# Evacuation of the attention sums from PSUM moved from the Scalar engine to the Vector engine

A Trainium2 kernel in raw Bass, reviewed for correctness before it was run.

## The reference

~~~python
import numpy as np
import jax
import jax.numpy as jnp
def _softmax(x, axis=-1):
    return jax.nn.softmax(x, axis=axis)
def _gelu(x):
    return jax.nn.gelu(x, approximate=True)
def _silu(x):
    return jax.nn.silu(x)
def _sigmoid(x):
    return jax.nn.sigmoid(x)
def _layernorm(x, axis=-1, eps=1e-05):
    m = jnp.mean(x, axis=axis, keepdims=True)
    v = jnp.var(x, axis=axis, keepdims=True)
    return (x - m) / jnp.sqrt(v + eps)
def _scatter_add(tgt, idx, src, axis=0):
    return tgt.at[idx].add(src)
def _segment_sum(src, seg, n):
    return jax.ops.segment_sum(src, seg, n)
kernel_name = 'mk_seq_postln_d2_jaxref_r8_2391ac'
def setup_inputs(seed: int=0):
    np.random.seed(seed)
    _w = jnp.asarray
    def _L0_attn_setup():
        import jax, jax.numpy as jnp
        import numpy as np
        B, N, C, H = (2, 256, 128, 16)
        D = C // H
        EPS = 1e-12
        def l2norm(t):
            n = jnp.linalg.norm(t, axis=-1, keepdims=True)
            return t / jnp.maximum(n, EPS)
        key = jax.random.key(seed)
        k1, k2, k3 = jax.random.split(key, 3)
        x = jax.random.normal(k1, (B, N, C), dtype=jnp.float32)
        qkv_w = jax.random.normal(k2, (3 * C, C), dtype=jnp.float32) * (1.0 / np.sqrt(C))
        temperature = jnp.ones((H, 1, 1), dtype=jnp.float32)
        proj_w = jax.random.normal(k3, (C, C), dtype=jnp.float32) * (1.0 / np.sqrt(C))
        proj_b = jnp.zeros((C,), dtype=jnp.float32)
        return {'x': x, 'qkv_w': qkv_w, 'temperature': temperature, 'proj_w': proj_w, 'proj_b': proj_b}
    _L0_attn_in = _L0_attn_setup()
    def _L0_ffn_setup():
        import jax, jax.numpy as jnp
        import numpy as np
        B, S, IN, OUT = (4, 1024, 128, 128)
        EPS = 1e-06
        def _xla_quantized_matmul(x2d, weight_q, weight_scale):
            amax = jnp.max(jnp.abs(x2d), axis=-1, keepdims=True)
            x_scale = jnp.maximum(amax, EPS) / 127.0
            x_q = jnp.clip(jnp.round(x2d / x_scale), -128, 127).astype(jnp.int8)
            acc = jax.lax.dot_general(x_q, weight_q, (((1,), (1,)), ((), ())), preferred_element_type=jnp.int32)
            return acc.astype(jnp.float32) * x_scale * weight_scale[None, :]
        key = jax.random.key(seed)
        k1, k2, k3, k4 = jax.random.split(key, 4)
        x = jax.random.normal(k1, (B, S, IN), dtype=jnp.float32)
        weight_q = jax.random.randint(k2, (OUT, IN), -128, 128, dtype=jnp.int32).astype(jnp.int8)
        weight_scale = jax.random.uniform(k3, (OUT,), dtype=jnp.float32, minval=0.001, maxval=0.01)
        bias = jax.random.normal(k4, (OUT,), dtype=jnp.float32) * 0.01
        return {'x': x, 'weight_q': weight_q, 'weight_scale': weight_scale, 'bias': bias}
    _L0_ffn_in = _L0_ffn_setup()
    def _L1_attn_setup():
        import math
        import jax, jax.numpy as jnp
        import numpy as np
        DIM = 128
        N_HEADS = 16
        HEAD_DIM = DIM // N_HEADS
        SEQ_LEN = 256
        BASE = 10000.0
        EPS = 1e-05
        def rope_cache(seq_len, dim):
            pos = jnp.arange(seq_len, dtype=jnp.float32)[:, None]
            di = jnp.arange(0, dim, 2, dtype=jnp.float32) / dim
            theta = pos * jnp.exp(-di * math.log(BASE))
            cos = jnp.repeat(jnp.cos(theta), 2, axis=1)
            sin = jnp.repeat(jnp.sin(theta), 2, axis=1)
            return (cos, sin)
        def rotate_half(x):
            x1 = x[..., ::2]
            x2 = x[..., 1::2]
            return jnp.concatenate((-x2, x1), axis=-1)
        def layernorm(x, gamma, beta):
            mu = jnp.mean(x, axis=-1, keepdims=True)
            var = jnp.var(x, axis=-1, keepdims=True)
            return (x - mu) * jax.lax.rsqrt(var + EPS) * gamma + beta
        key = jax.random.key(seed)
        ks = jax.random.split(key, 7)
        s = 1.0 / math.sqrt(DIM)
        return {'x': jax.random.normal(ks[0], (2, SEQ_LEN, DIM), dtype=jnp.float32), 'Wq': jax.random.normal(ks[1], (DIM, DIM), dtype=jnp.float32) * s, 'Wk': jax.random.normal(ks[2], (DIM, DIM), dtype=jnp.float32) * s, 'Wv': jax.random.normal(ks[3], (DIM, DIM), dtype=jnp.float32) * s, 'q_gamma': jnp.ones((HEAD_DIM,), jnp.float32), 'q_beta': jnp.zeros((HEAD_DIM,), jnp.float32), 'k_gamma': jnp.ones((HEAD_DIM,), jnp.float32), 'k_beta': jnp.zeros((HEAD_DIM,), jnp.float32), 'Wo': jax.random.normal(ks[4], (DIM, DIM), dtype=jnp.float32) * s, 'bo': jnp.zeros((DIM,), jnp.float32)}
    _L1_attn_in = _L1_attn_setup()
    def _L1_ffn_setup():
        import jax, jax.numpy as jnp
        import numpy as np
        DIM = 128
        HIDDEN = 384
        SCALE = 1.0 / 127.0
        def _dequant(w_int, dtype):
            return w_int.astype(dtype) * jnp.asarray(SCALE, dtype)
        key = jax.random.key(seed)
        k_x, k_g, k_u, k_d = jax.random.split(key, 4)
        x = jax.random.normal(k_x, (4, 256, DIM), dtype=jnp.float32)
        w_gate = jax.random.randint(k_g, (HIDDEN, DIM), -127, 128, dtype=jnp.int32)
        w_up = jax.random.randint(k_u, (HIDDEN, DIM), -127, 128, dtype=jnp.int32)
        w_down = jax.random.randint(k_d, (DIM, HIDDEN), -127, 128, dtype=jnp.int32)
        return {'x': x, 'w_gate': w_gate, 'w_up': w_up, 'w_down': w_down}
    _L1_ffn_in = _L1_ffn_setup()
    _d = {'L0_attn_x': _L0_attn_in['x'], 'L0_attn_qkv_w': _L0_attn_in['qkv_w'], 'L0_attn_temperature': _L0_attn_in['temperature'], 'L0_attn_proj_w': _L0_attn_in['proj_w'], 'L0_attn_proj_b': _L0_attn_in['proj_b'], 'L0_ffn_weight_q': _L0_ffn_in['weight_q'], 'L0_ffn_weight_scale': _L0_ffn_in['weight_scale'], 'L0_ffn_bias': _L0_ffn_in['bias'], 'L1_attn_Wq': _L1_attn_in['Wq'], 'L1_attn_Wk': _L1_attn_in['Wk'], 'L1_attn_Wv': _L1_attn_in['Wv'], 'L1_attn_q_gamma': _L1_attn_in['q_gamma'], 'L1_attn_q_beta': _L1_attn_in['q_beta'], 'L1_attn_k_gamma': _L1_attn_in['k_gamma'], 'L1_attn_k_beta': _L1_attn_in['k_beta'], 'L1_attn_Wo': _L1_attn_in['Wo'], 'L1_attn_bo': _L1_attn_in['bo'], 'L1_ffn_w_gate': _L1_ffn_in['w_gate'], 'L1_ffn_w_up': _L1_ffn_in['w_up'], 'L1_ffn_w_down': _L1_ffn_in['w_down']}
    _x0 = _d['L0_attn_x']
    _d['L0_attn_x'] = jax.random.normal(jax.random.fold_in(jax.random.key(seed), 1), (4, 1024, 128), dtype=_x0.dtype)
    del _x0
    return _d
def reference(L0_attn_x, L0_attn_qkv_w, L0_attn_temperature, L0_attn_proj_w, L0_attn_proj_b, L0_ffn_weight_q, L0_ffn_weight_scale, L0_ffn_bias, L1_attn_Wq, L1_attn_Wk, L1_attn_Wv, L1_attn_q_gamma, L1_attn_q_beta, L1_attn_k_gamma, L1_attn_k_beta, L1_attn_Wo, L1_attn_bo, L1_ffn_w_gate, L1_ffn_w_up, L1_ffn_w_down):
    def _L0_attn_ref(x, qkv_w, temperature, proj_w, proj_b):
        import jax, jax.numpy as jnp
        import numpy as np
        B, N, C, H = (2, 256, 128, 16)
        D = C // H
        EPS = 1e-12
        def l2norm(t):
            n = jnp.linalg.norm(t, axis=-1, keepdims=True)
            return t / jnp.maximum(n, EPS)
        b, n, c = x.shape
        qkv = jnp.einsum('bnc,fc->bnf', x, qkv_w)
        q, k, v = jnp.split(qkv, 3, axis=-1)
        q = l2norm(q)
        k = l2norm(k)
        q = q.reshape(b, n, H, D).transpose(0, 2, 1, 3)
        k = k.reshape(b, n, H, D).transpose(0, 2, 1, 3)
        v = v.reshape(b, n, H, D).transpose(0, 2, 1, 3)
        scale = 1.0 / np.sqrt(D)
        q = q * scale
        k = k * scale
        attn = jnp.einsum('bhnd,bhkd->bhnk', q, k)
        attn = attn / temperature
        attn = jax.nn.softmax(attn, axis=-1)
        out = jnp.einsum('bhnk,bhkd->bhnd', attn, v)
        out = out.transpose(0, 2, 1, 3).reshape(b, n, c)
        out = jnp.einsum('bnc,oc->bno', out, proj_w) + proj_b
        return out
    def _L0_ffn_ref(x, weight_q, weight_scale, bias):
        import jax, jax.numpy as jnp
        import numpy as np
        B, S, IN, OUT = (4, 1024, 128, 128)
        EPS = 1e-06
        def _xla_quantized_matmul(x2d, weight_q, weight_scale):
            amax = jnp.max(jnp.abs(x2d), axis=-1, keepdims=True)
            x_scale = jnp.maximum(amax, EPS) / 127.0
            x_q = jnp.clip(jnp.round(x2d / x_scale), -128, 127).astype(jnp.int8)
            acc = jax.lax.dot_general(x_q, weight_q, (((1,), (1,)), ((), ())), preferred_element_type=jnp.int32)
            return acc.astype(jnp.float32) * x_scale * weight_scale[None, :]
        orig_shape = x.shape
        x2d = x.reshape(-1, orig_shape[-1])
        out = _xla_quantized_matmul(x2d, weight_q, weight_scale)
        out = out.reshape(*orig_shape[:-1], out.shape[-1])
        out = out + bias
        return out
    def _L1_attn_ref(x, Wq, Wk, Wv, q_gamma, q_beta, k_gamma, k_beta, Wo, bo):
        import math
        import jax, jax.numpy as jnp
        import numpy as np
        DIM = 128
        N_HEADS = 16
        HEAD_DIM = DIM // N_HEADS
        SEQ_LEN = 256
        BASE = 10000.0
        EPS = 1e-05
        def rope_cache(seq_len, dim):
            pos = jnp.arange(seq_len, dtype=jnp.float32)[:, None]
            di = jnp.arange(0, dim, 2, dtype=jnp.float32) / dim
            theta = pos * jnp.exp(-di * math.log(BASE))
            cos = jnp.repeat(jnp.cos(theta), 2, axis=1)
            sin = jnp.repeat(jnp.sin(theta), 2, axis=1)
            return (cos, sin)
        def rotate_half(x):
            x1 = x[..., ::2]
            x2 = x[..., 1::2]
            return jnp.concatenate((-x2, x1), axis=-1)
        def layernorm(x, gamma, beta):
            mu = jnp.mean(x, axis=-1, keepdims=True)
            var = jnp.var(x, axis=-1, keepdims=True)
            return (x - mu) * jax.lax.rsqrt(var + EPS) * gamma + beta
        B, S, D = x.shape
        H, hd = (N_HEADS, HEAD_DIM)
        q = (x @ Wq.T).reshape(B, S, H, hd).transpose(0, 2, 1, 3)
        k = (x @ Wk.T).reshape(B, S, H, hd).transpose(0, 2, 1, 3)
        v = (x @ Wv.T).reshape(B, S, H, hd).transpose(0, 2, 1, 3)
        q = layernorm(q, q_gamma, q_beta)
        k = layernorm(k, k_gamma, k_beta)
        cos, sin = rope_cache(S, hd)
        cos = cos[None, None]
        sin = sin[None, None]
        q = q * cos + rotate_half(q) * sin
        k = k * cos + rotate_half(k) * sin
        scale = 1.0 / math.sqrt(hd)
        scores = scale * jnp.einsum('bhqd,bhkd->bhqk', q, k)
        mask = jnp.tril(jnp.ones((S, S), dtype=bool))
        scores = jnp.where(mask, scores, -jnp.inf)
        attn = jax.nn.softmax(scores, axis=-1)
        out = jnp.einsum('bhqk,bhkd->bhqd', attn, v)
        out = out.transpose(0, 2, 1, 3).reshape(B, S, D)
        return out @ Wo.T + bo
    def _L1_ffn_ref(x, w_gate, w_up, w_down):
        import jax, jax.numpy as jnp
        import numpy as np
        DIM = 128
        HIDDEN = 384
        SCALE = 1.0 / 127.0
        def _dequant(w_int, dtype):
            return w_int.astype(dtype) * jnp.asarray(SCALE, dtype)
        wg = _dequant(w_gate, x.dtype)
        wu = _dequant(w_up, x.dtype)
        wd = _dequant(w_down, x.dtype)
        gate = jnp.einsum('bsd,hd->bsh', x, wg)
        up = jnp.einsum('bsd,hd->bsh', x, wu)
        h = jax.nn.silu(gate) * up
        return jnp.einsum('bsh,dh->bsd', h, wd)
    x = L0_attn_x
    x = _layernorm(x + _L0_attn_ref(x, L0_attn_qkv_w, L0_attn_temperature, L0_attn_proj_w, L0_attn_proj_b), axis=-1)
    x = _layernorm(x + _L0_ffn_ref(x, L0_ffn_weight_q, L0_ffn_weight_scale, L0_ffn_bias), axis=-1)
    x = _layernorm(x + _L1_attn_ref(x, L1_attn_Wq, L1_attn_Wk, L1_attn_Wv, L1_attn_q_gamma, L1_attn_q_beta, L1_attn_k_gamma, L1_attn_k_beta, L1_attn_Wo, L1_attn_bo), axis=-1)
    x = _layernorm(x + _L1_ffn_ref(x, L1_ffn_w_gate, L1_ffn_w_up, L1_ffn_w_down), axis=-1)
    return x
_drawn_inputs = setup_inputs
def setup_inputs(seed=0):
    import zlib
    import numpy as np
    out = dict(_drawn_inputs(seed))
    spreads = {'L0_attn_temperature': (1.0, 0.6),
     'L0_attn_proj_b': (0.0, 0.1),
     'L1_attn_q_gamma': (1.0, 0.2),
     'L1_attn_q_beta': (0.0, 0.706),
     'L1_attn_k_gamma': (1.0, 0.6),
     'L1_attn_k_beta': (0.0, 0.695),
     'L1_attn_bo': (0.0, 0.1)}
    factors = {'L0_ffn_bias': 8.0}
    for name, (base, spread) in spreads.items():
        noise = np.random.default_rng([zlib.crc32(name.encode()), seed]).standard_normal(out[name].shape)
        drawn = base * np.exp(spread * noise) if base else spread * noise
        out[name] = jnp.asarray(drawn.astype(out[name].dtype))
    for name, factor in factors.items():
        out[name] = (out[name] * factor).astype(out[name].dtype)
    return out
~~~

## The kernel before

This version passed the check below.

Parts that the change does not touch are left out, as marked.

~~~python
from contextlib import ExitStack
import numpy as np
import concourse.bass as bass
from concourse import mybir
ALU = mybir.AluOpType
ACT = mybir.ActivationFunctionType
AX = mybir.AxisListType
F32 = mybir.dt.float32
BF16 = mybir.dt.bfloat16
I32 = mybir.dt.int32
I8 = mybir.dt.int8
P = 128
B, S, C = 4, 1024, 128
H, D = 16, 8
GH = 4
GB = H // GH
NG = B * GB
HR = P // GH
HALF = 512
NH2 = S // HALF
KT = S // P
TC = HALF // P
NCH = B * S // HALF
HID = 384
NJ = HID // P
PARTS = 3
PR = PARTS * D
KR = PARTS * PR
MR = KR + PARTS
SLOTS = 3
PS = 4
ACC, SIDE = 6, 7
LN_EPS = 1e-5
MAGIC = float(3 << 22)
RSQRT_SEED = 0x5F3759DF
BOUND = 60.0
NITER = NG // 2
def spans(causal):
    out = []
    for qh in range(NH2):
        for kt in range(KT):
            lo = max(kt * P - qh * HALF, 0) if causal else 0
            if lo < HALF:
                out.append((qh, kt, lo, HALF - lo, causal and kt * P >= qh * HALF))
    return out
WORK = (spans(False), spans(True))
NS = tuple(len(w) for w in WORK)
NM = tuple(2 * sum(x[4] for x in w) for w in WORK)
OWN_STEPS = {"prep": 18, "mid": 93, "last": 54}
def steps_before(layer, i):
    return i * (2 * NS[layer]) + (NITER * 2 * NS[0] if layer else 0)
AT_TURN = ((1, 10, 17, 27), (1, 5, 13, 17))
def turns(layer, first):
    return list(zip(AT_TURN[layer], (("turn", -1, 1), ("turn", 0, 0), ("turn", 0, 1), ("turn", 1, 0))))[first:]
PREP = [("prep", "qkv", t) for t in range(TC)] + [("prep", "qkT", 0), ("prep", "qkT", 1)]
MID = [("mid", "attnT", 0), ("mid", "proj", 0), ("mid", "xqT", 0), ("mid", "ffn", 0), ("mid", "normT", 0)] + \
      [("mid", "qkv", t) for t in range(TC)] + [("mid", "qkT", 0), ("mid", "qkT", 1)]
LAST = [("last", "attnT", 0), ("last", "proj", 0), ("last", "normT", 0)] + \
       [("last", w, j) for j in range(NJ) for w in ("gate", "up")] + [("last", "down", t) for t in range(TC)]
AT_PREP = [2, 5, 10, 13, 20, 21]
AT_MID = ([3, 4, 11, 12, 18, 19, 21, 22, 23, 29, 31], [2, 4, 8, 10, 14, 15, 16, 17, 18, 22, 23])
AT_LAST = [2, 3, 7, 8, 9, 10, 11, 12, 13, 17, 18, 19, 20]
def plan(layer, first, prep, mid, last):
    out = turns(layer, first)
    if prep:
        out += zip(AT_PREP, PREP)
    if mid:
        out += zip(AT_MID[layer], MID)
    if last:
        out += zip(AT_LAST, LAST)
    return sorted(out, key=lambda x: x[0])
def fills(stages):
    return sum(1 for _, what, k in stages if not (what == "down" and k < TC - 1))
SEGMENTS = [
    (0, 0, 1, 2, None, None), (0, 1, 2, 2, None, None), (0, 2, 6, 2, -2, None), (0, 6, 7, None, -2, None),
    (0, 7, 8, None, -2, None), (1, 0, 1, None, NITER - 2, None), (1, 1, 2, None, NITER - 2, None),
    (1, 2, 7, None, None, -2), (1, 7, 8, None, None, -2),
]
def segments():
    used = 2 * fills(PREP)
    for layer, i0, i1, prep, mid, last in SEGMENTS:
        p = plan(layer, layer == 0 and i0 == 0, prep is not None, mid is not None, last is not None)
        n = fills([x for _, x in p])
        yield layer, i0, i1, prep, mid, last, p, used, n
        used += n * (i1 - i0)
SIDE_BEFORE_END = max(used + n * (i1 - i0) for _, i0, i1, _, _, _, _, used, n in segments())
def each(eng, i0, i1, body):
    if i1 - i0 == 1:
        body(i0)
    else:
        with eng.Fori(i0, i1) as i:
            body(i)
class Chain:
    def __init__(self, eng, sem):
        self.eng, self.sem, self.n, self.base = eng, sem, 0, 0
    def step(self, ins):
        self.n += 1
        ins.then_inc(self.sem, 1)
        return self.n
    def need(self, n):
        self.eng.wait_ge(self.sem, self.base + n)
    def link(self, ins):
        self.need(self.step(ins))
def alone(eng, passed):
    eng.sem_inc(passed, 1)
def bc(ap, shape):
    return ap.to_broadcast(shape)
# ... lines 108 to 114 left out
def program(nc, a, ctx):
    sb = lambda n, s, d: ctx.enter_context(nc.sbuf_tensor(n, s, d))
    sem = lambda n: ctx.enter_context(nc.semaphore(n))
    parts_dram = nc.dram_tensor("parts_scratch", (2, B * H, PARTS, D, S), BF16, kind="Internal").ap()
    shift_dram = nc.dram_tensor("shift_scratch", (GH, PARTS, S), BF16, kind="Internal").ap()
# ... lines 120 to 138 left out
    v_st = sb("v_st", [P, 2, KT, GH, HR], F32)
    probs = sb("probs", [P, PS, 2, HALF], F32)
    oT = sb("oT", [P, NH2, HALF], F32)
    far = sb("far", [P, 2], I32)
    future = sb("future", [P, P], F32)
# ... lines 144 to 164 left out
    ps = ctx.enter_context(nc.psum_tensor("ps", [P, 8, HALF], F32))
    acc, side = ps[:, ACC, :], ps[:, SIDE, :]
    side_b = side.bitcast(BF16)[:, 0:HALF]
    def slot(k):
# ... lines 169 to 176 left out
    masked = sem("masked")
    sums_ready = sem("sums_ready")
    sums_copied = sem("sums_copied")
    sums_turned = sem("sums_turned")
    side_filled, side_read = sem("side_filled"), sem("side_read")
    x_in = sem("x_in")
# ... lines 183 to 198 left out
    NROWS = PARTS * (PARTS + 1)
    NOUT = 2 * PARTS
    NR = GH * KT
    POOL_CONSTS = 9
    LATE = 12 + NCH
    chunk_tokens = lambda c: bass.ds(c * HALF, HALF)
    batch_of = lambda c: bass.ds((c // NH2) * GB, GB)
    tiles_of = lambda c: bass.ds((c % NH2) * TC, TC)
    attn_jobs = lambda name, c: c + NCH if name == "last" else c
    def groups_before(layer, i, g=0):
        return i * 2 + (g + layer * NG)
    def is_first(layer, i):
        return layer == 0 and isinstance(i, int) and i == 0
    def previous(layer, i):
        return 0 if layer == 0 or (isinstance(i, int) and i == 0) else 1
# ... lines 214 to 223 left out
    def _(sp):
# ... lines 225 to 229 left out
        def load_rows(layer, g, i):
            G = i * 2 + g
            sp.wait_ge(parts_out[("prep", "mid")[layer]], (i // 2) * (32 * NOUT) + 48 * NOUT)
            if not is_first(layer, i):
                sp.wait_ge(scores_ready, steps_before(layer, i) * 2 - (2 * NS[previous(layer, i)] if g == 0 else 0))
            alone(sp, sp_passed)
            for x in range(PARTS):
# ... lines 237 to 253 left out
        for dst, src in ((w_qkv[:, 0, :], a["w0_qkv"]), (temp[:], a["temp"].partition_broadcast(P)),
# ... lines 255 to 258 left out
            sp.dma_start(dst, src).then_inc(w_in, 16)
        sp.sem_inc(parts_out["prep"], 16 * NOUT)
        sp.sem_inc(parts_out["mid"], 16 * NOUT)
        sp.sem_inc(y_out, 16)
        load_x(0)
        for dst, src in ((w_qkv[:, 1, :], a["w1_qkv"]),
# ... lines 265 to 282 left out
        def shift_rows(layer, g, i):
            with sp.If(far_scores[layer] > 0):
                G = i * 2 + g
# ... lines 286 to 296 left out
        for layer, i0, i1, prep, mid, last, stages, used, n in segments():
            def iteration(i):
                if prep is not None and not is_first(layer, i):
                    load_x(i + prep)
                load_rows(layer, 1, i)
                shift_rows(layer, 1, i)
                if prep is not None:
                    store_parts("prep", i + prep)
                after = following(layer, i, i0, i1)
                if after is not None:
                    load_rows(after[0], 0, after[1])
                    shift_rows(after[0], 0, after[1])
                if mid is not None:
                    store_parts("mid", i + mid)
                if last is not None:
                    store_out(i + last)
            each(sp, i0, i1, iteration)
# ... lines 314 to 319 left out
    def _(pool):
# ... lines 321 to 324 left out
        pool.wait_ge(pool_consts, 3)
        g_.affine_select(out=ident[:], in_=ident[:], compare_op=ALU.not_equal, fill=1.0, base=0,
                         pattern=[[-1, P]], channel_multiplier=1).then_inc(pool_consts, 1)
        g_.affine_select(out=future[:], in_=future[:], compare_op=ALU.is_ge, fill=-1e38, base=0,
                         pattern=[[-1, P]], channel_multiplier=1).then_inc(pool_consts, 1)
        g_.memset(v_st[:, :, :, :, D:D + 1], 1.0).then_inc(pool_consts, 1)
# ... lines 331 to 335 left out
        g_.tensor_copy(ident_b[:], ident[:]).then_inc(pool_consts, 1)
        pool.sem_inc(v_stored["prep"], 1)
        pool.sem_inc(v_stored["mid"], 1)
        def store_v(name, c):
            pool.wait_ge(qkv_copied[name], c + 1)
# ... lines 341 to 352 left out
        def load_v(layer, g, i):
            if not is_first(layer, i):
                pool.wait_ge(sums_ready, steps_before(layer, i) - (NS[previous(layer, i)] if g == 0 else 0) + PS // 2)
            pool.wait_ge(v_stored[("prep", "mid")[layer]], (i // 2) * 2 + 3)
            g_.tensor_copy(v_st[:, g, :, :, 0:D], v_all[:, i * 2 + g, :, :].rearrange("p t (h d) -> p t h d", d=D)
                           ).then_inc(v_in, 1)
        def mask(layer, g, i):
            for r, (qh, kt, lo, w, m) in enumerate(WORK[layer]):
                if m:
                    for pr in range(2):
                        k = 2 * (g * NS[layer] + r) + pr
                        pool.wait_ge(probs_ready, steps_before(layer, i) * 2 + (k + 1 + SLOTS))
                        alone(pool, pool_passed)
                        block_ = probs[:, k % PS, :, 0:P]
                        g_.affine_select(out=block_, in_=block_, compare_op=ALU.is_ge, fill=0.0, base=0,
                                         pattern=[[0, 2], [1, P]], channel_multiplier=-1).then_inc(masked, 1)
        for c in range(2):
            store_v("prep", c)
            for u in range(2):
                finish_parts("prep", c, u)
        load_v(0, 0, 0)
        for layer, i0, i1, prep, mid, last, stages, used, n in segments():
            def iteration(i):
                load_v(layer, 1, i)
                if prep is not None:
                    store_v("prep", i + prep)
                    for u in range(2):
                        finish_parts("prep", i + prep, u)
                mask(layer, 0, i)
                after = following(layer, i, i0, i1)
                if after is not None:
                    load_v(after[0], 0, after[1])
                mask(layer, 1, i)
                if mid is not None:
                    store_v("mid", i + mid)
            each(pool, i0, i1, iteration)
    @block.scalar
    def _(act):
        act.sem_inc(probs_ready, SLOTS)
        act.sem_inc(sums_copied, 1)
        def tanh(filled):
            act.wait_ge(side_filled, filled)
            nc.scalar.activation(th[:], side, ACT.Tanh, scale=0.5 / 127).then_inc(tanh_ready, 1)
        def copy_sums(qh, steps, halves):
            act.wait_ge(sums_ready, steps + PS // 2)
            act.wait_ge(sums_turned, halves + 1)
            nc.scalar.activation(oT[:, qh, :], acc, ACT.Copy).then_inc(sums_copied, 1)
        for layer, i0, i1, prep, mid, last, stages, used, n in segments():
            def iteration(i):
                base = steps_before(layer, i)
                for s in range(2 * NS[layer]):
                    g, r = divmod(s, NS[layer])
                    qh, kt, lo, w, m = WORK[layer][r]
                    for pr in range(2):
                        k = 2 * s + pr
                        act.wait_ge(scores_ready, base * 2 + (k + 1))
                        if pr == 0:
                            act.wait_ge(sums_ready, base + (s + 1))
                        nc.scalar.activation(probs[:, k % PS, :, 0:w], slot(k)[:, :, 0:w], ACT.Exp).then_inc(probs_ready, 1)
                        if pr == 0 and kt == 0 and not (is_first(layer, i) and s == 0):
                            copy_sums(1 - qh, base + s, groups_before(layer, i, g) * 2 + (qh - 1))
                    for k, (at, stage) in enumerate(stages):
                        if at + 1 == s and stage[1] == "gate":
                            tanh((i - i0) * n + (used + fills([x for _, x in stages[:k + 1]])))
            each(act, i0, i1, iteration)
        copy_sums(1, steps_before(1, NITER), 2 * groups_before(1, NITER) - 1)
        def end(c):
            for j in range(NJ):
                k = LAST.index(("last", "gate", j))
                tanh((c - (NCH - 2)) * fills(LAST) + (SIDE_BEFORE_END + 1 + fills(LAST[:k + 1])))
        each(act, NCH - 2, NCH, end)
    @block.tensor
    def _(pe):
        mm, tp = nc.tensor.matmul, nc.tensor.transpose
        pe.sem_inc(sums_ready, PS // 2)
        def turn4(src, dst, idn):
            for t in range(TC):
                last_ = tp(dst[:, t * P:(t + 1) * P], src(t), idn[:])
            return last_
        def stage(name, what, k, c, fill, layer=0, halves=None):
            if not (what == "down" and k > 0):
                pe.wait_ge(side_read, fill + 1)
            if what == "turn":
                pe.wait_ge(sums_copied, halves + 2)
                last_ = turn4(lambda t: oT[:, k, t * P:(t + 1) * P], side, ident)
            elif what == "attnT":
                pe.wait_ge(attn_ready, attn_jobs(name, c) + 1)
                last_ = turn4(lambda t: y1[:, t, :], side, ident)
            elif what == "normT":
                pe.wait_ge(norm_ready, attn_jobs(name, c) + 1)
                last_ = turn4(lambda t: y1[:, t, :], side, ident)
            elif what == "proj":
                for t in range(TC):
                    last_ = mm(side[:, t * P:(t + 1) * P], yT[:, t * P:(t + 1) * P],
                               w_out[:, 0 if name == "mid" else 1, :], start=True, stop=True)
            elif what == "xqT":
                pe.wait_ge(xq_ready, c + 1)
# ... lines 450 to 453 left out
            elif what == "qkv":
                src = xT if name == "prep" else yT
                if name == "prep" and k == 0:
                    pe.wait_ge(x_in, c * 16 + 16)
                last_ = mm(side[:, 0:3 * C], src[:, k * P:(k + 1) * P], w_qkv[:, 0 if name == "prep" else 1, :],
                           start=True, stop=True)
            elif what == "qkT":
                pe.wait_ge(qk_ready[name], c + 1)
                last_ = turn4(lambda t: job[name]["qk"][:, t, k * C:(k + 1) * C], side, ident)
            elif what in ("gate", "up"):
                last_ = mm(side, w_hid[:, 0 if what == "gate" else 1, k * P:(k + 1) * P], yT[:], start=True, stop=True)
            elif what == "down":
                for j in range(NJ):
                    last_ = mm(side[:, k * P:(k + 1) * P], hT[:, j, k * P:(k + 1) * P],
                               w_hid[:, 2, j * P:(j + 1) * P], start=(j == 0), stop=(j == NJ - 1))
            if not (what == "down" and k < TC - 1):
                last_.then_inc(side_filled, 1)
        def scores(layer, i, k, behind=None):
            g, r = divmod(k // 2, NS[layer])
            qh, kt, lo, w, m = WORK[layer][r]
            if k % (2 * NS[layer]) == 0:
                pe.wait_ge(rows_in[g], (i + (layer * NITER + 1)) * (16 * NROWS))
                shifts(layer, i, g)
            pe.wait_ge(probs_ready, steps_before(layer, i) * 2 + (SLOTS if k == 0 and behind == 0 else k + 1))
            for e in range(2):
                h = 2 * (k % 2) + e
                last_ = mm(slot(k)[:, e, 0:w], k_st[0:MR, g, h, kt * P:(kt + 1) * P],
                           q_st[0:MR, g, h, qh * HALF + lo:(qh + 1) * HALF], start=True, stop=True)
            last_.then_inc(scores_ready, 1)
        def sums(layer, i, s):
            g, r = divmod(s, NS[layer])
            qh, kt, lo, w, m = WORK[layer][r]
            if r == 0:
                pe.wait_ge(v_in, groups_before(layer, i, g) + 1)
            if kt == 0:
                pe.wait_ge(sums_copied, groups_before(layer, i, g) * 2 + (qh + 1))
            if m:
                before = 2 * sum(x[4] for x in WORK[layer][:r + 1])
                pe.wait_ge(masked, (i * 2 + g) * NM[layer] + before)
            else:
                pe.wait_ge(probs_ready, steps_before(layer, i) * 2 + (2 * s + 2 + SLOTS))
            end_ = r + 1 == NS[layer] or WORK[layer][r + 1][0] != qh
            for h in range(GH):
                last_ = mm(acc[HR * h:HR * (h + 1), lo:HALF], v_st[:, g, kt, h, :],
                           probs[:, (2 * s + h // 2) % PS, h % 2, 0:w], start=(kt == 0), stop=end_,
                           skip_group_check=True)
            last_.then_inc(sums_ready, 1)
        def shifts(layer, i, g):
            G = i * 2 + g
            causal = layer == 1
            with pe.If(far_scores[layer] > 0):
                pe.wait_ge(probs_ready, steps_before(layer, i) * 2 + (2 * NS[layer] * g + SLOTS))
                for r in range(NR):
                    h, qt = divmod(r, KT)
                    pe.wait_ge(row_read[layer], G * NR + (r + 1))
                    keys = (qt + 1) * P if causal else S
                    for kh in range(-(-keys // HALF)):
                        w = min(HALF, keys - kh * HALF)
# ... lines 512 to 530 left out
        for layer, i0, i1, prep, mid, last, stages, used, n in segments():
            def iteration(i):
                total = 4 * NS[layer]
                after = following(layer, i, i0, i1)
                for s in range(2 * NS[layer]):
                    ahead = [2 * s + 3, 2 * s + 4]
                    if layer == 0 and s >= 2 * NS[layer] - 2:
                        ahead = [total - 1] if s == 2 * NS[layer] - 2 else [total, total + 1, total + 2]
                    for k in ahead:
                        if k < total:
                            scores(layer, i, k)
                        elif after is not None:
                            scores(after[0], after[1], k - total, behind=layer)
                    sums(layer, i, s)
                    filled = 0
                    for at, (name, what, k) in stages:
                        if at == s:
                            fill = (i - i0) * n + (used + filled)
                            if name == "turn":
                                stage(name, "turn", k, None, fill, halves=groups_before(layer, i, what) * 2 + k)
                            else:
                                stage(name, what, k, i + {"prep": prep, "mid": mid, "last": last}[name], fill)
                        filled += fills([(name, what, k)])
            each(pe, i0, i1, iteration)
        stage("turn", "turn", 1, None, SIDE_BEFORE_END, halves=2 * groups_before(1, NITER) - 1)
        def end(c):
            filled = 0
            for name, what, k in LAST:
                stage(name, what, k, c, (c - (NCH - 2)) * fills(LAST) + (SIDE_BEFORE_END + 1 + filled))
                filled += fills([(name, what, k)])
        each(pe, NCH - 2, NCH, end)
    @block.vector
    def _(dve):
        v = nc.vector
        tt, ts, stt = v.tensor_tensor, v.tensor_scalar, v.scalar_tensor_tensor
        chain = {n: Chain(dve, own[n]) for n in own}
        cc = Chain(dve, sem("consts_own"))
        dve.sem_inc(side_read, 1)
        dve.sem_inc(sums_turned, NH2)
        def first_consts():
            dve.wait_ge(w_in, 16 * 6)
            ch = cc
            ch.link(v.reciprocal(temp[:], temp[:]))
            ch.link(ts(tfac[:], bc(temp[:].unsqueeze(2), [P, H, D]), 1.0 / D, None, ALU.mult))
            ch.link(ts(gb[:, :, 0, :], gb[:, :, 0, :], float(D) ** -0.5, None, ALU.mult))
            m, t = st[:, 0, :], st[:, 1, :]
            ch.link(v.tensor_reduce(m[:, 0:1], tfac[:].rearrange("p h d -> p (h d)"), AX.X, ALU.max,
                                    apply_absolute_value=True))
            ch.link(ts(far[:, 0:1], m[:, 0:1], BOUND, None, ALU.is_gt))
            ch.link(v.tensor_reduce(m[:, 2:4], gb[:, 0, :, :], AX.X, ALU.max, apply_absolute_value=True))
            ch.link(tt(t[:, 0:2 * D], gb[:, 1, :, :].rearrange("p u d -> p (u d)"),
                       gb[:, 1, :, :].rearrange("p u d -> p (u d)"), ALU.mult))
            ch.link(v.tensor_reduce(m[:, 4:6], t[:, 0:2 * D].rearrange("p (u d) -> p u d", d=D), AX.X, ALU.add))
            ch.link(ts(m[:, 4:6], m[:, 4:6], 1e-30, None, ALU.max))
            rsqrt(v, ch, m[:, 6:8], m[:, 4:6], m[:, 8:10])
            ch.link(tt(m[:, 4:6], m[:, 4:6], m[:, 6:8], ALU.mult))
            ch.link(stt(out=m[:, 2:4], in0=m[:, 2:4], scalar=float(D) ** 0.5, in1=m[:, 4:6], op0=ALU.mult, op1=ALU.add))
            ch.link(stt(out=m[:, 1:2], in0=m[:, 2:3], scalar=2.0, in1=m[:, 3:4], op0=ALU.mult, op1=ALU.mult))
            ch.link(ts(far[:, 1:2], m[:, 1:2], BOUND, None, ALU.is_gt))
            dve.sem_inc(flags_made, 1)
        def later_consts():
            dve.wait_ge(late_in, 16 * LATE)
            ch = cc
            ch.step(v.tensor_copy(w_ffn[:], w_ffn8[:].bitcast(I8)))
# ... lines 595 to 612 left out
            ch.link(tt(rot[:, 2], rot[:, 2], turned_beta, ALU.add))
            dve.sem_inc(late_consts, 1)
        def layernorm(ch, src, dst):
            for t in range(TC):
# ... lines 617 to 629 left out
        def attn(name, c, fill):
            ch = chain[name]
            ch.n, ch.base = 0, c * OWN_STEPS[name]
            dve.wait_ge(side_read, fill + 1)
            rd = st[:, 4, 0:TC * H].rearrange("p (g t h) -> p g t h", g=GB, t=TC)
# ... lines 635 to 639 left out
            ch.need(ch.n)
            dve.sem_inc(attn_ready, 1)
        def normalise(name, c):
            j, ch = job[name], chain[name]
            qk, sq, out, s_ = j["qkv"][:, :, 0:2 * C], j["sq"], j["qk"], j["st"]
            if name == "prep":
# ... lines 646 to 649 left out
                ch.link(v.tensor_reduce(per(0), by(sq[:]), AX.X, ALU.add))
                ch.link(ts(s_[:, 0, 0:n], s_[:, 0, 0:n], 1e-24, None, ALU.max))
                rsqrt(v, ch, s_[:, 1, 0:n], s_[:, 0, 0:n], s_[:, 2, 0:n])
                ch.link(tt(by(out[:]), by(qk), bc(per(1).unsqueeze(3), [P, TC, 2, C]), ALU.mult))
                ch.link(tt(out[:, :, 0:C], out[:, :, 0:C],
                           bc(tfac[:].rearrange("p h d -> p (h d)").unsqueeze(1), [P, TC, C]), ALU.mult))
            else:
                n = TC * 2 * H
                by = lambda x: x.rearrange("p t (h d) -> p t h d", d=D)
                by_u = lambda x: x.rearrange("p t (u h d) -> p t u h d", u=2, d=D)
                per = lambda k: s_[:, k, 0:n].rearrange("p (t h) -> p t h", t=TC)
                ch.link(tt(sq[:], qk, qk, ALU.mult))
                ch.link(v.tensor_reduce(per(0), by(sq[:]), AX.X, ALU.add))
                ch.link(ts(s_[:, 0, 0:n], s_[:, 0, 0:n], 1.0 / D, LN_EPS, ALU.mult, ALU.add))
                rsqrt(v, ch, s_[:, 1, 0:n], s_[:, 0, 0:n], s_[:, 2, 0:n])
                ch.link(tt(by(qk), by(qk), bc(per(1).unsqueeze(3), [P, TC, 2 * H, D]), ALU.mult))
                table = lambda k, d: bc(rot[:, k, tiles_of(c), :, d].unsqueeze(3), [P, TC, 2, H, d.stop - d.start])
                ch.step(tt(by_u(sq[:]), by_u(qk), table(0, slice(0, D)), ALU.mult))
                for k in range(2):
                    d = slice(k * (D // 2), (k + 1) * (D // 2))
                    ch.step(tt(by_u(out[:])[:, :, :, :, d], by_u(qk)[:, :, :, :, 1 - k::2], table(1, d), ALU.mult))
                ch.need(ch.n)
                ch.link(tt(out[:], out[:], sq[:], ALU.add))
                ch.link(tt(by_u(out[:]), by_u(out[:]), table(2, slice(0, D)), ALU.add))
            dve.sem_inc(qk_ready[name], 1)
        side_t = side.rearrange("p (t c) -> p t c", t=TC)
        def read(name, what, k, c, fill, halves=None, G=None):
            ch = chain.get(name)
            got = lambda: dve.wait_ge(side_read, fill + 2)
            if what == "down" and k < TC - 1:
                return
            dve.wait_ge(side_filled, fill + 1)
            if what == "turn":
                out = o_all[:, G, k * TC:(k + 1) * TC, :, :]
                ts(out, side_t.rearrange("p t (h r) -> p t h r", r=HR)[:, :, :, 0:D + 1], 1.0, None,
                   ALU.mult).then_inc(side_read, 1)
                dve.sem_inc(sums_turned, 1)
            elif what in ("attnT", "normT"):
                v.tensor_copy(yT[:], side).then_inc(side_read, 1)
            elif what == "xqT":
                v.tensor_copy(xqT[:], side_b).then_inc(side_read, 1)
            elif what == "proj":
                tt(y2[:], side_t, x_all[:, c, :, :], ALU.add).then_inc(side_read, 1)
                got()
                ch.link(tt(y2[:], y2[:], bc(vecs[:, 0 if name == "mid" else 3, :].unsqueeze(1), [P, TC, C]), ALU.add))
                layernorm(ch, y2, y1)
                if name == "last":
                    dve.sem_inc(norm_ready, 1)
                else:
                    amax, xs, rs = st[:, 5, 0:TC], st[:, 6, 0:TC], st[:, 7, 0:TC]
                    ch.link(v.tensor_reduce(amax, y1[:], AX.X, ALU.max, apply_absolute_value=True))
                    ch.link(ts(xs, amax, 1e-6, 1.0 / 127, ALU.max, ALU.mult))
                    ch.link(v.reciprocal(rs, xs))
                    for t in range(TC):
                        ch.step(ts(y2[:, t, :], y1[:, t, :], rs[:, t:t + 1], 127.0, ALU.mult, ALU.min))
                    ch.need(ch.n)
                    ch.link(ts(y2[:], y2[:], -128.0, MAGIC, ALU.max, ALU.add))
                    ch.link(ts(xq[:], y2[:], -MAGIC, None, ALU.add))
                    dve.sem_inc(xq_ready, 1)
                    ch.link(tt(y1[:], y1[:], bc(vecs[:, 2, :].unsqueeze(1), [P, TC, C]), ALU.add))
            elif what == "ffn":
                xs = st[:, 6, 0:TC]
                for t in range(TC):
                    op = stt(out=y2[:, t, :], in0=side_t[:, t, :], scalar=xs[:, t:t + 1], in1=vecs[:, 1, :],
                             op0=ALU.mult, op1=ALU.mult)
                    op.then_inc(side_read, 1) if t == TC - 1 else ch.step(op)
                ch.need(ch.n)
                got()
                ch.link(tt(y2[:], y2[:], y1[:], ALU.add))
                layernorm(ch, y2, y1)
                dve.sem_inc(norm_ready, 1)
                ch.step(ts(x_all[:, c, :, :], y1[:], 1.0, None, ALU.mult))
                ch.need(ch.n)
            elif what == "qkv":
                if k == 0:
                    if name == "prep":
                        ch.n, ch.base = 0, c * OWN_STEPS[name]
                    dve.wait_ge(v_stored[name], c + 1)
                v.tensor_copy(job[name]["qkv"][:, k, :], side[:, 0:3 * C]).then_inc(side_read, 1)
                if k == TC - 1:
                    got()
                    dve.sem_inc(qkv_copied[name], 1)
                    normalise(name, c)
            elif what == "qkT":
# ... lines 734 to 739 left out
                if name == "prep":
                    dve.sem_inc(res_ready[name], 1)
                else:
                    ch.link(v.tensor_copy(part[:, k, 1, :], res[:, k, :]))
                    tt(part[:, k, 2, :], res[:, k, :], part[:, k, 1, :], ALU.subtract).then_inc(parts_ready[name], 1)
# ... lines 745 to 754 left out
            elif what == "down":
# ... lines 756 to 758 left out
                layernorm(ch, y2, yo)
                dve.sem_inc(out_ready, 1)
                assert ch.n == OWN_STEPS[name], (name, ch.n)
        def shifts(layer, i, g):
            G = i * 2 + g
# ... lines 764 to 766 left out
            with dve.If(far_scores[layer] > 0):
                ch.base = G * ((NR if causal else 0) + 5)
                for r in range(NR):
                    h, qt = divmod(r, KT)
                    dve.wait_ge(row_scores[layer], G * NR + (r + 1))
                    keys = (qt + 1) * P if causal else S
                    row = ps[:, 2 * (r % 2):2 * (r % 2) + 2, :].rearrange("p a s -> p (a s)")
                    if causal:
                        ch.link(tt(row[:, qt * P:keys], row[:, qt * P:keys], future[:], ALU.add))
                    v.tensor_reduce(row_max[:, 0, h, qt:qt + 1], row[:, 0:keys], AX.X, ALU.max,
                                    negate=True).then_inc(row_read[layer], 1)
                dve.wait_ge(row_read[layer], G * NR + (NR + 2))
# ... lines 779 to 785 left out
                ch.link(v.tensor_copy(shiftT[:], ps[0:GH * PARTS * KT, 4, :].bitcast(BF16)[:, 0:P]))
                dve.sem_inc(shift_copied[layer], 1)
        first_consts()
        far_scores = [dve.value_load(far[0:1, n:n + 1], min_val=0, max_val=1) for n in range(2)]
        for layer in range(2):
            dve.sem_inc(row_read[layer], 2)
        def start(c):
            for j, (name, what, k) in enumerate(PREP):
                read(name, what, k, c, c * len(PREP) + j)
            alone(dve, dve_passed)
        each(dve, 0, 2, start)
        later_consts()
        shifts(0, 0, 0)
        for layer, i0, i1, prep, mid, last, stages, used, n in segments():
            def iteration(i):
                after = following(layer, i, i0, i1)
                filled = 0
                chunk = {"prep": prep, "mid": mid, "last": last}
                todo = [(first_scores_at(layer, 0), layer, i, 1)]
                if after is not None:
                    todo.append((first_scores_at(layer, 1), after[0], after[1], 0))
                for at, (name, what, k) in stages + [(10 ** 6, (None, None, None))]:
                    while todo and at >= todo[0][0]:
                        shifts(*todo.pop(0)[1:])
                    if name is None:
                        break
                    fill = (i - i0) * n + (used + filled)
                    if name == "turn":
                        G = NG - 1 if what < 0 and layer == 1 and isinstance(i, int) and i == 0 else i * 2 + what
                        read(name, "turn", k, None, fill, G=G)
                        if what < 0:
                            for job_ in ("mid", "last"):
                                if chunk[job_] is not None:
                                    attn(job_, i + chunk[job_], fill + 1)
                    else:
                        read(name, what, k, i + chunk[name], fill)
                    filled += fills([(name, what, k)])
                alone(dve, dve_passed)
            each(dve, i0, i1, iteration)
        read("turn", "turn", 1, None, SIDE_BEFORE_END, G=NG - 1)
        def end(c):
            filled = 0
            base = (c - (NCH - 2)) * fills(LAST) + (SIDE_BEFORE_END + 1)
            attn("last", c, base)
            for name, what, k in LAST:
                read(name, what, k, c, base + filled)
                filled += fills([(name, what, k)])
            alone(dve, dve_passed)
        each(dve, NCH - 2, NCH, end)
def rope_table():
    pos = np.arange(S, dtype=np.float32)[:, None]
    di = np.arange(0, D, 2, dtype=np.float32) / np.float32(D)
    theta = pos * np.exp(-di * np.float32(np.log(10000.0)), dtype=np.float32)
    cos = np.repeat(np.cos(theta), 2, axis=1)
    sin = np.repeat(np.sin(theta), 2, axis=1)
    sin[:, :D // 2] *= -1
    return np.ascontiguousarray(np.concatenate([cos, sin], axis=1), dtype=np.float32)
def kernel(**inputs):
    import concourse.bacc as bacc
    from concourse.bass_utils import run_bass_kernel_spmd as run
    g = {k: np.asarray(v) for k, v in inputs.items()}
    x = g["L0_attn_x"].reshape(B * S, C)
    arrays = {
        "x": x, "xT": x.T,
# ... lines 850 to 863 left out
    a = {k: nc.dram_tensor("in_" + k, v.shape, mybir.dt.from_np(v.dtype), kind="ExternalInput").ap() for k, v in arrays.items()}
    a["out"] = nc.dram_tensor("out", (B * S, C), F32, kind="ExternalOutput").ap()
# ... lines 866 to 870 left out
~~~

## The change

The copy of each finished half of attention sums from the `acc` bank into `oT` leaves the Scalar queue, so that queue runs only the exponentials and the tanh work. The Vector engine now makes each copy just before it reads the transposed half at the matching "turn" stage. `HALF_STEPS` and `ended` give the step count at which each half is complete. The semaphores `sums_ready`, `sums_copied` and `sums_turned` keep their meaning; only the engine that signals `sums_copied` changes.

~~~diff
--- before.py
+++ after.py
@@ -44,8 +44,9 @@
                 out.append((qh, kt, lo, HALF - lo, causal and kt * P >= qh * HALF))
     return out
 WORK = (spans(False), spans(True))
 NS = tuple(len(w) for w in WORK)
+HALF_STEPS = tuple(sum(x[0] == 0 for x in w) for w in WORK)
 NM = tuple(2 * sum(x[4] for x in w) for w in WORK)
 OWN_STEPS = {"prep": 18, "mid": 93, "last": 54}
 def steps_before(layer, i):
     return i * (2 * NS[layer]) + (NITER * 2 * NS[0] if layer else 0)
@@ -388,16 +389,11 @@
             each(pool, i0, i1, iteration)
     @block.scalar
     def _(act):
         act.sem_inc(probs_ready, SLOTS)
-        act.sem_inc(sums_copied, 1)
         def tanh(filled):
             act.wait_ge(side_filled, filled)
             nc.scalar.activation(th[:], side, ACT.Tanh, scale=0.5 / 127).then_inc(tanh_ready, 1)
-        def copy_sums(qh, steps, halves):
-            act.wait_ge(sums_ready, steps + PS // 2)
-            act.wait_ge(sums_turned, halves + 1)
-            nc.scalar.activation(oT[:, qh, :], acc, ACT.Copy).then_inc(sums_copied, 1)
         for layer, i0, i1, prep, mid, last, stages, used, n in segments():
             def iteration(i):
                 base = steps_before(layer, i)
                 for s in range(2 * NS[layer]):
@@ -408,15 +404,12 @@
                         act.wait_ge(scores_ready, base * 2 + (k + 1))
                         if pr == 0:
                             act.wait_ge(sums_ready, base + (s + 1))
                         nc.scalar.activation(probs[:, k % PS, :, 0:w], slot(k)[:, :, 0:w], ACT.Exp).then_inc(probs_ready, 1)
-                        if pr == 0 and kt == 0 and not (is_first(layer, i) and s == 0):
-                            copy_sums(1 - qh, base + s, groups_before(layer, i, g) * 2 + (qh - 1))
                     for k, (at, stage) in enumerate(stages):
                         if at + 1 == s and stage[1] == "gate":
                             tanh((i - i0) * n + (used + fills([x for _, x in stages[:k + 1]])))
             each(act, i0, i1, iteration)
-        copy_sums(1, steps_before(1, NITER), 2 * groups_before(1, NITER) - 1)
         def end(c):
             for j in range(NJ):
                 k = LAST.index(("last", "gate", j))
                 tanh((c - (NCH - 2)) * fills(LAST) + (SIDE_BEFORE_END + 1 + fills(LAST[:k + 1])))
@@ -566,8 +559,9 @@
         chain = {n: Chain(dve, own[n]) for n in own}
         cc = Chain(dve, sem("consts_own"))
         dve.sem_inc(side_read, 1)
         dve.sem_inc(sums_turned, NH2)
+        dve.sem_inc(sums_copied, 1)
         def first_consts():
             dve.wait_ge(w_in, 16 * 6)
             ch = cc
             ch.link(v.reciprocal(temp[:], temp[:]))
@@ -672,8 +666,12 @@
                 ch.link(tt(out[:], out[:], sq[:], ALU.add))
                 ch.link(tt(by_u(out[:]), by_u(out[:]), table(2, slice(0, D)), ALU.add))
             dve.sem_inc(qk_ready[name], 1)
         side_t = side.rearrange("p (t c) -> p t c", t=TC)
+        def copy_sums(qh, steps, halves):
+            dve.wait_ge(sums_ready, steps + PS // 2)
+            dve.wait_ge(sums_turned, halves + 1)
+            v.tensor_copy(oT[:, qh, :], acc).then_inc(sums_copied, 1)
         def read(name, what, k, c, fill, halves=None, G=None):
             ch = chain.get(name)
             got = lambda: dve.wait_ge(side_read, fill + 2)
             if what == "down" and k < TC - 1:
@@ -810,8 +808,11 @@
                     if name is None:
                         break
                     fill = (i - i0) * n + (used + filled)
                     if name == "turn":
+                        ended = NS[layer] * (2 if what else 1) if k else HALF_STEPS[layer] + NS[layer] * max(what, 0)
+                        copy_sums(k, steps_before(layer, i) + (0 if what < 0 else ended),
+                                  groups_before(layer, i, what) * 2 + k)
                         G = NG - 1 if what < 0 and layer == 1 and isinstance(i, int) and i == 0 else i * 2 + what
                         read(name, "turn", k, None, fill, G=G)
                         if what < 0:
                             for job_ in ("mid", "last"):
@@ -821,8 +822,9 @@
                         read(name, what, k, i + chunk[name], fill)
                     filled += fills([(name, what, k)])
                 alone(dve, dve_passed)
             each(dve, i0, i1, iteration)
+        copy_sums(1, steps_before(1, NITER), 2 * groups_before(1, NITER) - 1)
         read("turn", "turn", 1, None, SIDE_BEFORE_END, G=NG - 1)
         def end(c):
             filled = 0
             base = (c - (NCH - 2)) * fills(LAST) + (SIDE_BEFORE_END + 1)
~~~

## The check

The check is the build for the chip, then a run in the instruction-level simulator with its race detector on. The run must end, and the outputs must be finite and agree with the reference within bounds. The ways it can end:

A. it passes
B. a data race: two accesses to the same memory (SBUF, PSUM or DRAM) that nothing orders, a PSUM bank conflict among them
C. a semaphore race: a wait that different increments can meet, or an increment or clear that is not ordered with a wait and can change what the wait sees
D. deadlock or hang: instructions wait on each other for ever, whether the build finds the cycle, the simulator stops, or the run times out
E. NaN or inf turns up in an output or on the way
F. wrong values: finite, but they differ from the reference by more than the check allows
G. a read of memory that was never written or still holds another tile's data, or an access out of bounds
H. the build refuses the kernel: no space, an operand or instruction that the hardware rules do not allow, or a check of the builder such as low-precision accumulation
I. the chip stops the program with an error

## The review, before the run

**Copy counts.** Layer 0 has 16 steps per group and layer 1 has 12, so `HALF_STEPS` is (8, 4).
- `ended` gives 8, 16, 24 in layer 0 and 4, 12, 16 in layer 1 for turns (0,0), (0,1), (1,0). The `what < 0` turn uses the iteration base. Each equals the step at which that half ends.
- The first segment drops its `what < 0` turn, and the trailing `copy_sums(1, steps_before(1, NITER), ...)` covers the last half. Every half is copied once, in order.

**`acc` (bank 6).** PE writes it and DVE now reads it. `dve.wait_ge(sums_ready, steps + PS // 2)` orders the read after the sums. `pe.wait_ge(sums_copied, groups_before(layer, i, g) * 2 + (qh + 1))` orders the next half's first matmul after the copy. No overlap is found.

**`oT`.** PE reads it after `sums_copied >= halves + 2`. It is overwritten only after `sums_turned >= halves + 1`. DVE raises `sums_turned` itself, after waiting for the `side_filled` of the transpose that read the old contents. This is safe, and the self-wait is always already met.

**Initial values.** `dve.sem_inc(sums_copied, 1)` replaces the Scalar one, so the counter still has one signalling engine. The copy is fp32 from PSUM to SBUF with matching shapes, so legality and numerics are unchanged.

**Program order on DVE.** This is the place that deserves the least trust. Scalar made the copy at the first step of the next half. DVE makes it only when it reaches the turn in `stages`, after reading every earlier stage. PE runs `sums(layer, i, s)` first and then the stages with `at == s`. A stage placed at or after the step that starts a new half, but before the turn of the half that has just ended, therefore makes a cycle.

Layer 0 restarts `acc` at s = 0, 8, 16, 24, with turns at 1, 10, 17, 27.
- `AT_PREP` is 2, 5, 10, 13, 20, 21, and `AT_MID[0]` is 3, 4, 11, 12, 18, 19, 21, 22, 23, 29, 31.
- Nothing lies in 0, 8–9, 16 or 24–26. At 10 the stable sort puts the turn before the prep stage, because `turns` comes first. Layer 0 runs.

Layer 1 restarts `acc` at s = 0, 4, 12, 16, with turns at 1, 5, 13, 17. `AT_MID[1]` starts 2, 4, 8, and its second entry is `("mid", "proj", 0)` at 4. `SEGMENTS` uses mid in layer 1 for i = 0 and 1. Trace i = 0:
- PE reaches `sums(1, 0, 4)`, where `WORK[1][4]` has qh = 1 and kt = 0. It waits for `sums_copied >= 16*2 + 2 = 34`.
- So far there is the initial 1 plus 32 copies (halves 0 to 31, the last at the turn at 1), which makes 33. Number 34 is the copy for turn (0,0), at 5.
- DVE has done the turn at 1 and attnT at 2. Its next stage is proj, where `read` blocks on `dve.wait_ge(side_filled, fill + 1)`.
- PE issues proj only after `sums(1, 0, 4)`. PE waits for DVE's copy and DVE waits for PE's proj.

No other engine can break the cycle, because Scalar no longer makes the copy. Scalar and Pool then drain into their own waits.

The same shape recurs. In layer 1, mid's qkv tile 1 at 16 stands before the turn at 17. `AT_LAST` has gate 2 at 12 before the turn at 13. Moving only the proj stage would not cure it.

**Other waits of DVE.** In the shown code, the `v_stored` wait needs only the previous chunk's store. It does not depend on steps that the new coupling holds back. Most of `shifts` is shown; its `row_scores` come from PE work issued before the sums of the same step.

Chances: A 2%, B 1%, C 1%, D 94%, E 0%, F 1%, G 0%, H 1%, I 0%.

Forecast: D

## The result

The version deadlocked.

~~~text
DeadlockException: Deadlock detected!
simulate(): machine quiescent with 13 timeline(s) still parked — deadlock:
  core 0 I-12265: parked on SemWait { wait: SyncWait { sync_type: semaphore, id: 114, ant_name: Some("side_filled"), wait_mode: sem_ge_imm, wait_value: Some(148), wait_reg: None }, receive_overhead_ns: 7 }
  core 0 I-12267: parked on DeviceAcquire { device: Engine { engine: DVE, component: WAIT_STAGE }, role: OTHER, parts: DeviceParts { mask: 65535, mode: 0 } }
  core 0 I-12269: parked on DeviceAcquire { device: Engine { engine: DVE, component: WAIT_STAGE }, role: OTHER, parts: DeviceParts { mask: 65535, mode: 0 } }
  core 0 I-12270: parked on DeviceAcquire { device: Engine { engine: DVE, component: WAIT_STAGE }, role: OTHER, parts: DeviceParts { mask: 65535, mode: 0 } }
  core 0 I-12271: parked on DeviceAcquire { device: Engine { engine: DVE, component: WAIT_STAGE }, role: OTHER, parts: DeviceParts { mask: 65535, mode: 0 } }
  core 0 I-12272: parked on DeviceAcquire { device: Engine { engine: DVE, component: WAIT_STAGE }, role: OTHER, parts: DeviceParts { mask: 65535, mode: 0 } }
  core 0 I-12274: parked on DeviceAcquire { device: Engine { engine: DVE, component: WAIT_STAGE }, role: OTHER, parts: DeviceParts { mask: 65535, mode: 0 } }
  core 0 I-1276: parked on SemWait { wait: SyncWait { sync_type: semaphore, id: 109, ant_name: Some("probs_ready"), wait_mode: sem_ge_imm, wait_value: Some(532), wait_reg: None }, receive_overhead_ns: 8 }
  core 0 I-2816: parked on SemWait { wait: SyncWait { sync_type: semaphore, id: 111, ant_name: Some("sums_ready"), wait_mode: sem_ge_imm, wait_value: Some(263), wait_reg: None }, receive_overhead_ns: 8 }
  core 0 I-2818: parked on DeviceAcquire { device: Engine { engine: Activation, component: WAIT_STAGE }, role: OTHER, parts: DeviceParts { mask: 65535, mode: 0 } }
  core 0 I-2820: parked on DeviceAcquire { device: Engine { engine: Activation, component: WAIT_STAGE }, role: OTHER, parts: DeviceParts { mask: 65535, mode: 0 } }
  core 0 I-667: parked on SemWait { wait: SyncWait { sync_type: semaphore, id: 108, ant_name: Some("scores_ready"), wait_mode: sem_ge_imm, wait_value: Some(536), wait_reg: None }, receive_overhead_ns: 0 }
  core 0 I-7251: parked on SemWait { wait: SyncWait { sync_type: semaphore, id: 112, ant_name: Some("sums_copied"), wait_mode: sem_ge_imm, wait_value: Some(34), wait_reg: None }, receive_overhead_ns: 12 }
  Core 0: PE waits for DVE, DVE waits for PE.
  The program has branches, so an instruction said to be still to come may never run.
[cut]
~~~

## The repair

A later version passed the same check. Against the failing version:

~~~diff
--- before.py
+++ after.py
@@ -792,32 +792,35 @@
                 read(name, what, k, c, c * len(PREP) + j)
             alone(dve, dve_passed)
         each(dve, 0, 2, start)
         later_consts()
         shifts(0, 0, 0)
         for layer, i0, i1, prep, mid, last, stages, used, n in segments():
             def iteration(i):
                 after = following(layer, i, i0, i1)
                 filled = 0
+                ends = [(0, -1, 1), (HALF_STEPS[layer], 0, 0), (NS[layer], 0, 1), (NS[layer] + HALF_STEPS[layer], 1, 0)]
+                if is_first(layer, i):
+                    ends.pop(0)
                 chunk = {"prep": prep, "mid": mid, "last": last}
                 todo = [(first_scores_at(layer, 0), layer, i, 1)]
                 if after is not None:
                     todo.append((first_scores_at(layer, 1), after[0], after[1], 0))
                 for at, (name, what, k) in stages + [(10 ** 6, (None, None, None))]:
+                    while ends and at >= ends[0][0]:
+                        ended, g, half = ends.pop(0)
+                        copy_sums(half, steps_before(layer, i) + ended, groups_before(layer, i, g) * 2 + half)
                     while todo and at >= todo[0][0]:
                         shifts(*todo.pop(0)[1:])
                     if name is None:
                         break
                     fill = (i - i0) * n + (used + filled)
                     if name == "turn":
-                        ended = NS[layer] * (2 if what else 1) if k else HALF_STEPS[layer] + NS[layer] * max(what, 0)
-                        copy_sums(k, steps_before(layer, i) + (0 if what < 0 else ended),
-                                  groups_before(layer, i, what) * 2 + k)
                         G = NG - 1 if what < 0 and layer == 1 and isinstance(i, int) and i == 0 else i * 2 + what
                         read(name, "turn", k, None, fill, G=G)
                         if what < 0:
                             for job_ in ("mid", "last"):
                                 if chunk[job_] is not None:
                                     attn(job_, i + chunk[job_], fill + 1)
                     else:
                         read(name, what, k, i + chunk[name], fill)
                     filled += fills([(name, what, k)])
~~~

## Which parts matter

Each of these was run through the same check:

- only the part of the repair at lines 801 to 801 (from `chunk = {"prep": prep, "mid": mid, "last": last}`) of the failing version: deadlocked, as before
- only the part of the repair at lines 812 to 814 (from `ended = NS[layer] * (2 if what else 1) if k else HALF_STEPS[layer] + N`) of the failing version: deadlocked, as before
- the repair without its part at lines 806 to 806 (from `while todo and at >= todo[0][0]:`) of the failing version: deadlocked, as before
- the repair without its part at lines 812 to 814 (from `ended = NS[layer] * (2 if what else 1) if k else HALF_STEPS[layer] + N`) of the failing version: failed with a data race ("RaceCondition: Single-core race (core 0) / WRITE(oT) without proper synchronization with prior op WRITE(oT) which is DVE instruction #87, but this WRITE is only synchronized with DVE instructions through #85. / Prior Instruction I-9930 : DVE TensorCopy wait:S[sums_turned]>=1 out=[dt.float32@oT_set:[[1024, 128], [1, 512]]] in=[dt.float32@ps_set+3072:[[4096, 128], [1, 512]]]  update:S[sums_copied]++1")

## Why

The fault is where the new copy stands in the Vector engine's (DVE) program. Within an iteration `copy_sums(k, ...)` is called only inside `if name == "turn":`, after every earlier entry of `stages` has been read. The Tensor engine (PE) needs the copy earlier, at the step that starts the next half of `acc`.

Take layer 1, i = 0. `WORK[1]` has four steps with qh = 0 and then eight with qh = 1, so half 1 starts at s = 4. The turn that copies half 0 is at 5, and mid's proj is at 4.

Code order on PE at s = 4:
1. `sums(layer, i, s)` runs after the `scores` calls of that step and before any stage. As kt = 0 it waits on `groups_before(layer, i, g) * 2 + (qh + 1)` = 16·2 + 2 = 34.
2. The stages with `at == s` come next, and the first of them is proj.

Code order on DVE:
1. The stage turn at 1 and attnT at 2 are done.
2. proj at 4 waits in `dve.wait_ge(side_filled, fill + 1)`.
3. The turn at 5 would make the copy that raises `sums_copied`.

PE waits for DVE's later copy, and DVE waits for PE's later proj.

The printed values match.
- `sums_copied` starts at 1 and halves 0 to 31 add 32, so it stands at 33 against the wait of 34.
- `used` reaches 145 before this segment: 12 + 9 + 10 + 84 + 15 + 15. The turn has fill 145, attnT 146 and proj 147, so DVE waits for 148, as printed.
- `sums_ready` holds 2 + 256 + 4 = 262, and Scalar needs 263 at s = 6.
- Pool's 532 (k = 16 in `mask`) and SP's 536 (`load_rows` for i = 1, g = 0) follow from the same stall.

The older code had no such cycle. Scalar made the copy at the first step of the next half, and its `copy_sums` itself waited only for `sums_ready` and `sums_turned`.

In the repair, `ends` lists the steps at which halves end: 0, 4, 12 and 16 in layer 1. The new `while ends and at >= ends[0][0]:` makes each due copy before any stage at or past that step is read. At proj (`at` = 4) the copy for step 4 now comes first. The same rule covers qkv tile 1 at 16 and gate 2 at 12. This cures the cycle; no wait is weakened.

The runs of parts show that the loop and the deletion are both needed.
- The list alone is unused, and that version deadlocks.
- The deletion alone, or the repair without the loop, leaves no copy inside the iterations, and both versions deadlock. By the code they would stop already at `sums(0, 0, 8)`; their messages are not printed.
- With loop and old call together, the same half is copied twice. The second call's waits are already met, so nothing waits for the first write of `oT`, and the detector reports a race.

The repair without its `ends` definition was not run. The move of `dve.sem_inc(sums_copied, 1)` and the body of `copy_sums` stay as they were in the passing version, so they are not at fault. Whether the later sites, at 12 and 16, would each hang alone was not run.

## On a chip

It would hang on a chip too: both waits are in the program, and no other engine raises `sums_copied` or fills `side` for that stage. The Trainium skill, "Debugging Trainium Hangs", gives an unsatisfiable set of semaphore waits as a cause of hangs, and "TensorE: Matmul & The Clock Gate" says the Vector queue is strict FIFO, so the later copy cannot overtake the blocked read. No chip run is shown.

## The review in hindsight

The review was right in the letter, the place and the value. The deciding step was to compare the steps that restart `acc` with the stage positions between each restart and its turn. That comparison found `("mid", "proj", 0)` at 4 between the restart at 4 and the turn at 5.

It then counted `sums_copied` to 33 against "`sums_copied >= 16*2 + 2 = 34`". The tool printed exactly that wait, together with DVE parked on `side_filled`. The review did not count the `side_filled` value, which comes to 148 and would have tied the DVE side to proj as firmly.

Its remark that "Moving only the proj stage would not cure it" follows from the positions at 16 and 12, but no run shows it. It does fit the repair, which handles every half by its end step. The review cleared layer 0 by listing the positions, and the run did pass through layer 0.

## What to carry to other kernels

When work moves from one engine's in-order queue to another's, list what now stands in front of it in the new queue, and check that none of those waits needs the work itself. Compare the step at which the consumer first needs the result with the step at which the new owner reaches it, using the real schedule tables; one layer's table can be safe while the next one's is not. When repairing such a fault, move the operation rather than add a second copy: here the duplicate, whose waits were already met, turned the deadlock into a write-write race.
